# A change to a kernel

A Trainium2 kernel in raw Bass. Each change is traced through the code before it is run; then its result is given, and at the end why.

## The inputs

From the reference program:

~~~python
kernel_name = 'mk_vit_tower_d1_tok_img256_r4_7facf1'
~~~

The reference program's inputs, by name, type and shape:

~~~text
x: float32 [64, 64, 64, 3]
L0_tok_fc0_w: float32 [3, 32]
L0_tok_fc0_b: float32 [32]
L0_tok_sw0: float32 [32, 32, 20, 20]
L0_tok_cw0: float32 [32, 32]
L0_tok_cb0: float32 [32]
L0_tok_sw1: float32 [32, 32, 20, 20]
L0_tok_cw1: float32 [32, 32]
L0_tok_cb1: float32 [32]
L0_tok_sw2: float32 [32, 32, 20, 20]
L0_tok_cw2: float32 [32, 32]
L0_tok_cb2: float32 [32]
L0_tok_sw3: float32 [32, 32, 20, 20]
L0_tok_cw3: float32 [32, 32]
L0_tok_cb3: float32 [32]
L0_tok_fc1_w: float32 [32, 64]
L0_tok_fc1_b: float32 [64]
L0_tok_fc2_w: float32 [64, 1]
L0_tok_fc2_b: float32 [1]
L0_attn_Wq: float32 [64, 64]
L0_attn_bq: float32 [64]
L0_attn_Wk: float32 [64, 64]
L0_attn_bk: float32 [64]
L0_attn_Wv: float32 [64, 64]
L0_attn_bv: float32 [64]
L0_attn_Wo: float32 [64, 64]
L0_attn_bo: float32 [64]
L0_ffn_gate_w: float32 [64, 16]
L0_ffn_gate_b: float32 [16]
L0_ffn_w1: float32 [16, 64, 128]
L0_ffn_b1: float32 [16, 128]
L0_ffn_w2: float32 [16, 128, 64]
L0_ffn_b2: float32 [16, 64]
L0_ffn_gamma: float32 [64]
L0_ffn_beta: float32 [64]
~~~

## The kernel

This version passes the check below. Parts that the changes do not touch are left out, as marked.

~~~python
import numpy as np
import concourse.bass as bass
from concourse import mybir
from contextlib import ExitStack
IMAGES, H, W, C, MODES, LAYERS = 64, 64, 64, 32, 20, 4
GROUPS = 2
GI = IMAGES // GROUPS
Q = 4
QUADS = GI // Q
WL = W // 2
KH4, KHH = 4, MODES // 4
KHP = 32
SPEC = KHH * MODES * 2
MIXN = 10
MIXS = KHH * MODES // MIXN
MF = MIXN * 2 * GI
F1F = 64
TOK, D, E, F = IMAGES * H, 64, 16, 128
CH = 1024
CT = CH // 128
HALF = 512
EXPERT_STEPS = (CH // HALF) * E
STEPS = {"pe": 13, "act": 13, "dve": 62}
PLACE = {"var1": 5, "n1": 7, "k": 8, "sub": 13, "p0": 17, "p": 18, "o": 19, "h2": 20, "var2": 25, "n2_hl": 29,
         "diff": 35, "g": 50, "var3": 57}
EPS = 1e-5
assert GROUPS <= 2
def dft_constants():
# ... lines 29 to 31 left out
    cw, sw, chh, shh = np.cos(ang_w), np.sin(ang_w), np.cos(ang_h), np.sin(ang_h)
# ... lines 33 to 40 left out
    for a in range(2):
        c, s = cw[a * WL:(a + 1) * WL], sw[a * WL:(a + 1) * WL]
        fw[a, 0, :, :, 0], fw[a, 1, :, :, 0] = c, s
        fw[a, 0, :, :, 1], fw[a, 1, :, :, 1] = -s, c
        iw[0::2, a, 0], iw[1::2, a, 0] = twice * c.T, -twice * s.T
        iw[0::2, a, 1], iw[1::2, a, 1] = twice * s.T, twice * c.T
    iw3 = np.concatenate([iw.reshape(40, 128)] * 3 + [np.zeros((8, 128))])
    row = np.arange(128)[:, None]
    parts = [fh.reshape(128, 128), ih.reshape(128, 128), iw3, np.eye(128), fw.reshape(128, 40), row // 40 == 2, row // 40 < 2]
    return (np.concatenate(parts, 1) * np.array([0.125] * 384 + [1.0] * 128 + [0.125] * 40 + [1.0] * 2)).astype(np.float32)
def token_tower(nc, x_rows, x_cols, dft, mix_w, conv_w, conv_b, fc0_w, fc0_spec, fc1_w, fc1_b, fc2_w, fc2_b, h_dram):
    f32, f32r = mybir.dt.float32, mybir.dt.float32r
    ALU, ACT, AX = mybir.AluOpType, mybir.ActivationFunctionType, mybir.AxisListType
    ds = bass.ds
    with ExitStack() as ctx:
        def sb(name, shape, dt=f32):
            return ctx.enter_context(nc.sbuf_tensor(name, shape, dt))
        def sem(name):
            return ctx.enter_context(nc.semaphore(name))
        stored_b = sb("stored_b", [128, GI, 1024])
        spec = sb("spec", [128, KHH * MODES, 2, GI])
        mix_slot = [sb(f"mix_slot{u}", [128, MIXN, 128]) for u in range(2)]
        stage_b = [sb(f"stage_b{u}", [128, 8, 128]) for u in range(2)]
        stage_t = sb("stage_t", [128, KHH, 3, 40], f32r)
        pix = sb("pix", [128, 8, C, 4])
        y_sb = sb("y_sb", [128, KHP, C])
        u_sb = sb("u_sb", [128, 8, C, 4])
        tt_sb = sb("tt_sb", [120, MODES, C], f32r)
        inv_w3 = sb("inv_w3", [120, 128], f32r)
        consts = sb("consts", [128, 554])
        fwd_h, inv_h, inv_w = consts[:, 0:128], consts[:, 128:256], consts[0:120, 256:384]
        in_low, in_high = consts[0:120, 552:553], consts[0:120, 553:554]
        ident, fwd_w = consts[:, 384:512], consts[:, 512:552]
        conv_sb = sb("conv_sb", [128, LAYERS, 128])
# ... lines 75 to 91 left out
        ps = ctx.enter_context(nc.psum_tensor("ps", [128, 8, 512], f32))
        x_ps, y_ps, u_ps, t_ps = ps[:, 0:2], ps[:, 2:4], ps[:, 4:6], ps[:, 6:8]
        s_ps = ps[:, 2, 0:SPEC]
        yx_ps, sx_ps = ps[:, 2, 0:Q * 96], ps[0:3 * MODES, 3, 0:Q * 40]
        h_ps = ps[0:8, 0, :]
        ld_const = sem("ld_const")
        init_done, inv_w_cut = sem("init_done"), sem("inv_w_cut")
        ld_x = [sem(f"ld_x{u}") for u in range(2)]
        ld_mix = [sem(f"ld_mix{u}") for u in range(2)]
        pe_x, pe_bt, pe_y, pe_s = sem("pe_x"), sem("pe_bt"), sem("pe_y"), sem("pe_s")
        pe_tt, pe_u, pe_mix, pe_fc1, pe_fc2 = sem("pe_tt"), sem("pe_u"), sem("pe_mix"), sem("pe_fc1"), sem("pe_fc2")
        act_pix, act_b, act_mix, act_g = sem("act_pix"), sem("act_b"), sem("act_mix"), sem("act_g")
        dve_tt, dve_u, dve_y = sem("dve_tt"), sem("dve_u"), sem("dve_y")
        dve_s, dve_mix, dve_cb, dve_h = sem("dve_s"), sem("dve_mix"), sem("dve_cb"), sem("dve_h")
        ld_lift = sem("ld_lift")
        pe_yx, pe_sx, pe_lift, pe_b0 = sem("pe_yx"), sem("pe_sx"), sem("pe_lift"), sem("pe_b0")
        dve_yx, dve_sx, dve_lift, dve_bias, act_b0 = sem("dve_yx"), sem("dve_sx"), sem("dve_lift"), sem("dve_bias"), sem("act_b0")
        pool_b, dve_high, dve_t = sem("pool_b"), sem("dve_high"), sem("dve_t")
        st_h = [sem(f"st_h{u}") for u in range(2)]
        counted = [pe_yx, pe_sx, pe_lift, pe_b0, dve_yx, dve_sx, dve_lift, act_b0, pe_x, pe_bt, pe_y, pe_s, pe_tt, pe_u, pe_mix, pe_fc1, pe_fc2, act_pix, act_b, act_mix, act_g,
                   dve_tt, dve_u, dve_y, dve_s, dve_mix, dve_cb, dve_h, pool_b, dve_high, dve_t, *st_h]
        passed = sem("passed")
        def after(eng, s, n):
            eng.wait_ge(s, n + 1)
        block = ctx.enter_context(nc.Block())
        def image_loop(eng, body):
            body(0, None, 0, True, False)
            with eng.Fori(0, (GI - 2) // 2) as p:
                for k in range(2):
                    body(p * 2 + (1 + k), p * 2 + k, (1 + k) % 2, False, False)
            body(GI - 1, GI - 2, (GI - 1) % 2, False, True)
        NCONST = 7
        @block.sync
        def _(sp):
            for s in counted:
                sp.sem_inc(s, 1)
            for dst, src in ((consts[:, :], dft), (conv_sb[:, :, :], conv_w),
                             (convb_raw[:, :], conv_b), (fc1_sb[:, :, :], fc1_w), (fc1b_sb[:, :], fc1_b),
                             (fc2_sb[:, :, :], fc2_w), (fc2b_sb[:, :], fc2_b.to_broadcast([8, 1]))):
                sp.dma_start(dst, src).then_inc(ld_const, 16)
            def load_x(q, u, free):
                after(sp, pe_lift, free)
                sp.dma_start(x_a[u], x_rows[ds(q, 1)].rearrange("q p f -> p (q f)")).then_inc(ld_x[u], 16)
                sp.dma_start(x_b[u], x_cols[ds(q, 1)].rearrange("q p f -> p (q f)")).then_inc(ld_x[u], 16)
            def load_mix(s, u, free):
                after(sp, pe_mix, free)
                sp.dma_start(mix_slot[u][:, :, :].rearrange("p m o -> p (m o)"),
                             mix_w[ds(s, 1)].rearrange("s p f -> p (s f)")).then_inc(ld_mix[u], 16)
            with sp.Fori(0, GROUPS) as g:
                after(sp, pe_x, g * LAYERS * GI)
                after(sp, pe_bt, g * LAYERS * GI)
                q0 = g * QUADS
                load_x(q0, 0, q0)
                sp.dma_start(fc0_sb, fc0_w).then_inc(ld_lift, 16)
                sp.dma_start(lift_sb, fc0_spec).then_inc(ld_lift, 16)
                load_x(q0 + 1, 1, q0)
                with sp.Fori(0, QUADS // 2 - 1) as p:
                    for u in range(2):
                        load_x(q0 + p * 2 + 2 + u, u, q0 + p * 2 + u + 1)
                steps = LAYERS * MIXS
                load_mix(0, 0, g * (steps - 1))
                load_mix(1, 1, g * steps)
                with sp.Fori(0, steps // 2 - 1) as p:
                    for u in range(2):
                        load_mix(p * 2 + 2 + u, u, g * steps + p * 2 + 1 + u)
                with sp.Fori(0, GI // 2) as p:
                    for u in range(2):
                        m = g * GI + p * 2 + u
                        after(sp, dve_h, m + 1)
                        sp.dma_start(h_dram[ds(m, 1)].rearrange("m (r c) h -> (m r) (c h)", r=8),
                                     h_row[:, u, :]).then_inc(st_h[u], 16)
            for u in range(2):
                after(sp, st_h[u], 16 * IMAGES // 2)
        @block.gpsimd
        def _(gp):
            with gp.Fori(0, GROUPS) as g:
                with gp.Fori(0, LAYERS) as layer:
                    xbase = (g * LAYERS + layer) * GI
                    after(gp, act_b, xbase)
                    after(gp, act_b0, (g + 1) * QUADS * 8)
                    def stage(i, u, reads):
                        if reads is not None:
                            after(gp, pe_x, reads)
                        gp.sem_inc(passed, 1)
                        gp.tensor_copy(stage_b[u][:, :, :].rearrange("p a b -> p (a b)"),
                                       stored_b[:, ds(i, 1), :].rearrange("p a b -> p (a b)")).then_inc(pool_b, 1)
                    stage(0, 0, None)
                    stage(1, 1, None)
                    with gp.Fori(0, GI // 2 - 1) as p:
                        for u in range(2):
                            stage(p * 2 + 2 + u, u, xbase + p * 2 + u + 1)
        @block.tensor
        def _(pe):
            mm = pe.matmul
            a_flat = pix[:, :, :, :].rearrange("p (a b) c w -> p a (b c w)", a=2)
            pe.wait_ge(ld_const, 16 * NCONST)
            pe.wait_ge(init_done, 1)
            pe.wait_ge(inv_w_cut, 4)
            def transpose_pixels(n):
                after(pe, act_pix, n + 1)
                for b in range(8):
                    src = pix[:, b, :, :].rearrange("p c w -> p (c w)")
                    last = pe.transpose(t_ps[:, b // 4, (b % 4) * 128:(b % 4 + 1) * 128], src, ident)
                last.then_inc(pe_bt, 1)
            def forward_h(f):
                after(pe, dve_s, f)
                for a in range(2):
                    last = mm(y_ps[:, a, :], fwd_h, a_flat[:, a, :], start=True, stop=True)
                last.then_inc(pe_y, 1)
            def forward_w(f):
                after(pe, dve_y, f + 1)
                y = y_sb[:, :, :].rearrange("p k c -> p (k c)")
                for k in range(KHH):
                    last = mm(s_ps[:, k * 40:(k + 1) * 40], y[:, k * 128:(k + 1) * 128], fwd_w, start=True, stop=True)
                last.then_inc(pe_s, 1)
            def transpose_spec(v, n_before):
                after(pe, dve_t, v + 1)
                after(pe, act_b, n_before)
                pe.sem_inc(passed, 1)
                for k in range(KHH):
                    last = pe.transpose(t_ps[0:120, k // 4, (k % 4) * 128:(k % 4 + 1) * 128],
                                        stage_t[:, k, :, :].rearrange("p a b -> p (a b)").bitcast(f32), ident)
                last.then_inc(pe_tt, 1)
            def inverse_w(v):
                after(pe, dve_tt, v + 1)
                after(pe, dve_u, v)
                t = tt_sb[:, :, :].rearrange("p k o -> p (k o)")
                mm(u_ps[:, 0, :], inv_w3[:, :], t[:, 0:512], start=True, stop=True)
                mm(u_ps[:, 1, 0:128], inv_w3[:, :], t[:, 512:640], start=True, stop=True).then_inc(pe_u, 1)
            def conv_inverse_h(layer, u, v):
                after(pe, pool_b, v + 1)
                after(pe, dve_u, v + 1)
                wc = conv_sb[:, ds(layer, 1), :].rearrange("p a b -> p (a b)")
                uf = u_sb[:, :, :, :].rearrange("p (a b) o w -> p a (b o w)", a=2)
                for a in range(2):
                    mm(x_ps[:, a, :], inv_h, uf[:, a, :], start=True, stop=False, skip_group_check=True)
                    for b in range(4):
                        last = mm(x_ps[:, a, b * 128:(b + 1) * 128], stage_b[u][:, a * 4 + b, :], wc, start=False, stop=(b == 3), skip_group_check=True)
                last.then_inc(pe_x, 1)
            def mix(g, layer):
                gl = g * LAYERS + layer
                after(pe, dve_s, (g * (LAYERS - 1) + layer) * GI)
                after(pe, dve_lift, (g + 1) * QUADS)
                after(pe, act_b, (g * LAYERS + layer) * GI)
                after(pe, act_b0, (g + 1) * QUADS * 8)
                pe.sem_inc(passed, 1)
                with pe.Fori(0, MIXS // 2) as p:
                    for u, dst in ((0, (x_ps, y_ps)), (1, (t_ps, u_ps))):
                        done = gl * (MIXS // 2) + p
                        pe.wait_ge(ld_mix[u], done * 16 + 16)
                        after(pe, (dve_mix, act_mix)[u], done)
                        for m in range(MIXN):
                            src = spec[:, ds((p * 2 + u) * MIXN + m, 1), :, :].rearrange("p a r i -> p (a r i)")
                            for k in range(2):
                                o = dst[k][0:64].rearrange("p a b -> p (a b)")[:, m * 2 * GI:(m + 1) * 2 * GI]
                                last = mm(o, mix_slot[u][:, m, k * 64:(k + 1) * 64], src, start=True, stop=True)
                        last.then_inc(pe_mix, 1)
                done = (gl + 1) * (MIXS // 2)
                after(pe, dve_mix, done)
                after(pe, act_mix, done)
            with pe.Fori(0, GROUPS) as g:
                after(pe, act_b, g * LAYERS * GI)
                pe.wait_ge(ld_lift, g * 32 + 32)
                pe.sem_inc(passed, 1)
                def quad(q, loads, u):
                    pe.wait_ge(ld_x[u], loads)
                    pe.sem_inc(passed, 1)
                    mm(yx_ps, fwd_h, x_a[u], start=True, stop=True).then_inc(pe_yx, 1)
                    def fc0(b):
                        after(pe, act_b0, q * 8 + max(b - 1, 0))
                        pe.sem_inc(passed, 1)
                        mm(x_ps[:, b % 2, :], fc0_sb[:, b * 128:(b + 1) * 128], x_b[u], start=True, stop=True).then_inc(pe_b0, 1)
                    for b in range(4):
                        fc0(b)
# ... lines 266 to 268 left out
                    for i in range(Q):
                        last = mm(sx_ps[:, i * 40:(i + 1) * 40], yx_sb[:, i * 96:i * 96 + 3 * MODES], fwd_w,
                                  start=True, stop=True, skip_group_check=True)
                    last.then_inc(pe_sx, 1)
                    for b in range(4, 8):
                        fc0(b)
# ... lines 275 to 277 left out
                    for k in range(KHH):
                        last = mm(t_ps[:, k // 3, k % 3 * 160:(k % 3 + 1) * 160], lift_sb[:, k * 128:(k + 1) * 128], sx_sb,
                                  start=True, stop=True, skip_group_check=True)
                    last.then_inc(pe_lift, 1)
                with pe.Fori(0, QUADS // 2) as p:
                    for u in range(2):
# ... lines 284 to 289 left out
                    def layer_pass(i, prev, u, first, last):
                        v, f = v0 + i, f0 + i
                        conv_inverse_h(layer, u, v)
                        if not last:
                            transpose_spec(v + 1, v)
                        if not first:
                            forward_w(f - 1)
                        if not last:
                            inverse_w(v + 1)
                        transpose_pixels(v)
                        forward_h(f)
# ... lines 301 to 306 left out
                def fc1(m, c):
                    if c >= 2:
                        after(pe, act_g, m * 4 + c - 1)
                    mm(y_ps[:, c % 2, :], fc1_sb[:, c % 2, :], b_last[:, (c // 2) * 512:(c // 2 + 1) * 512],
                       start=True, stop=True).then_inc(pe_fc1, 1)
                def fc2(m, c):
                    after(pe, act_g, m * 4 + c + 1)
                    mm(h_ps, fc2_sb[:, c, :], g_sb[:, c % 2, :], start=c == 0, stop=c == 3).then_inc(pe_fc2, 1)
                def head(m, n, pixels, between):
                    after(pe, act_b, n + 1)
                    fc1(m, 0)
                    fc1(m, 1)
                    between()
                    after(pe, act_pix, pixels)
                    fc2(m, 0)
                    fc1(m, 2)
                    fc2(m, 1)
                    fc1(m, 3)
                    fc2(m, 2)
                    fc2(m, 3)
                def last_pass(i, prev, u, first, last):
                    v = v0 + i
                    after(pe, dve_h, g * GI + (0 if prev is None else prev))
                    conv_inverse_h(LAYERS - 1, u, v)
                    if not last:
                        transpose_spec(v + 1, v)
                    next_w = (lambda: None) if last else (lambda: inverse_w(v + 1))
                    if first:
                        next_w()
                    else:
                        head(g * GI + prev, v0 + prev, v + 1, next_w)
                    transpose_pixels(v)
# ... lines 339 to 343 left out
        def _(act):
            pix_f = pix[:, :, :, :].rearrange("p a c w -> p (a c w)")
            x_f = x_ps.rearrange("p a b -> p (a b)")
            t_f = t_ps.rearrange("p a b -> p (a b)")
            def to_pixels(n, func):
                after(act, pe_x, n + 1)
                after(act, pe_bt, n)
                act.activation(pix_f, x_f, func).then_inc(act_pix, 1)
            def store_b(n, dst):
                after(act, pe_bt, n + 1)
                act.activation(dst, t_f, ACT.Copy).then_inc(act_b, 1)
            with act.Fori(0, GROUPS) as g:
                def stored(i):
                    return stored_b[:, ds(i, 1), :].rearrange("p a b -> p (a b)")
                with act.Fori(0, QUADS) as q:
                    for b in range(8):
                        after(act, pe_b0, (g * QUADS + q) * 8 + b + 1)
                        act.activation(stored_b[:, ds(q * Q, Q), b * 128:(b + 1) * 128],
                                       x_ps[:, b % 2, :].rearrange("p (i f) -> p i f", i=Q), ACT.Copy).then_inc(act_b0, 1)
                def mix_evac(layer):
                    with act.Fori(0, MIXS // 2) as p:
                        gl = g * LAYERS + layer
                        after(act, pe_mix, gl * MIXS + p * 2 + 2)
                        for k, src in enumerate((t_ps, u_ps)):
                            dst = spec[k * 64:(k + 1) * 64, ds((p * 2 + 1) * MIXN, MIXN), :, :].rearrange("p m r i -> p (m r i)")
                            last = act.activation(dst, src[0:64].rearrange("p a b -> p (a b)")[:, 0:MF], ACT.Copy)
                        last.then_inc(act_mix, 1)
                with act.Fori(0, LAYERS - 1) as layer:
                    mix_evac(layer)
                    def layer_pass(i, prev, u, first, last):
                        after(act, pe_y, (g * (LAYERS - 1) + layer) * GI + i)
                        to_pixels((g * LAYERS + layer) * GI + i, ACT.Gelu)
                        store_b((g * LAYERS + layer) * GI + i, stored(i))
                    image_loop(act, layer_pass)
                mix_evac(LAYERS - 1)
                def head(m):
                    for c in range(4):
                        after(act, pe_fc1, m * 4 + c + 1)
                        after(act, pe_fc2, m * 4 + c - 1 if c >= 2 else m * 4)
                        act.activation(g_sb[:, c % 2, :], y_ps[:, c % 2, :], ACT.Gelu, bias=fc1b_sb[:, :]).then_inc(act_g, 1)
                def last_pass(i, prev, u, first, last):
                    n = (g * LAYERS + LAYERS - 1) * GI + i
                    to_pixels(n, ACT.Gelu)
                    if not first:
                        head(g * GI + prev)
                    store_b(n, b_last)
                image_loop(act, last_pass)
                head(g * GI + GI - 1)
        @block.vector
        def _(dve):
            dve.memset(u_ps, 0.0).then_inc(init_done, 1)
            dve.wait_ge(ld_const, 16 * NCONST)
            dve.tensor_scalar(convb_sb[:, :], convb_raw[:, :], float(H * W) ** 0.5, None, ALU.mult).then_inc(dve_cb, 1)
            after(dve, dve_cb, 1)
            dve.wait_ge(init_done, 1)
            rounded, rest, low = (spec[0:120, 2 * k:2 * k + 2, :, :].rearrange("p a b c -> p (a b c)") for k in range(3))
            rounded = rounded.bitcast(f32r)
            dve.tensor_copy(rounded, inv_w).then_inc(inv_w_cut, 1)
            dve.wait_ge(inv_w_cut, 1)
            dve.tensor_tensor(rest, inv_w, rounded.bitcast(f32), ALU.subtract).then_inc(inv_w_cut, 1)
            dve.wait_ge(inv_w_cut, 2)
            dve.tensor_scalar(low, rest, in_low, None, ALU.mult).then_inc(inv_w_cut, 1)
            dve.wait_ge(inv_w_cut, 3)
            dve.scalar_tensor_tensor(inv_w3[:, :], rounded.bitcast(f32), in_high, low, ALU.mult, ALU.add).then_inc(inv_w_cut, 1)
            dve.wait_ge(inv_w_cut, 4)
            def stage_spec(v, i):
                after(dve, pe_tt, v)
                src = spec[:, :, :, ds(i, 1)].rearrange("p (a k) r c -> p a (k r c)", a=KHH)
                for part in (0, 2):
                    dve.tensor_copy(stage_t[:, :, part, :], src).then_inc(dve_high, 1)
                after(dve, dve_high, 2 * v + 2)
                dve.tensor_tensor(stage_t[:, :, 1, :], src, stage_t[:, :, 0, :].bitcast(f32), ALU.subtract).then_inc(dve_t, 1)
            def copy_tt(v):
                after(dve, pe_tt, v + 1)
                after(dve, pe_u, v)
                dve.tensor_copy(tt_sb[:, :, :].rearrange("p k o -> p (k o)"),
                                t_ps[0:120].rearrange("p a b -> p (a b)")[:, 0:640]).then_inc(dve_tt, 1)
            def turn_u(v, n):
                after(dve, pe_u, v + 1)
                after(dve, pe_x, n)
                src = u_ps.rearrange("p a (k o) -> p o (a k)", o=C)
                dve.transpose(u_sb[:, :, :, :].rearrange("p b o w -> p o b w"), src).then_inc(dve_u, 1)
            def turn_y(f):
                after(dve, pe_y, f + 1)
                after(dve, pe_s, f)
                src = y_ps.rearrange("p a (b c w) -> p c (a b) w", b=4, w=4)
                dve.transpose(y_sb[:, :, :].rearrange("p k c -> p c k"), src).then_inc(dve_y, 1)
            def keep_spec(f, i):
                after(dve, pe_s, f + 1)
                dve.tensor_copy(spec[:, :, :, ds(i, 1)].rearrange("p a b c -> p (a b c)"), s_ps).then_inc(dve_s, 1)
            with dve.Fori(0, GROUPS) as g:
                for rows, cols, v in ((slice(0, 97), slice(0, Q * 40), 0.0), (slice(96, 97), slice(0, Q * 40, 40), float(H * W) ** 0.5)):
                    dve.memset(sx_sb[rows, cols], v).then_inc(dve_bias, 1)
                    dve.wait_ge(dve_bias, g * 2 + (1 if v == 0.0 else 2))
                dve.sem_inc(passed, 1)
                with dve.Fori(0, QUADS) as p:
                    q = g * QUADS + p
                    after(dve, pe_yx, q + 1)
                    after(dve, pe_sx, q)
                    for i in range(Q):
                        last = dve.transpose(yx_sb[:, i * 96:(i + 1) * 96].rearrange("p (k m) -> p m k", m=3),
                                             yx_ps[:, i * 96:(i + 1) * 96].rearrange("p (m w) -> p m w", w=WL))
                    last.then_inc(dve_yx, 1)
                    after(dve, pe_sx, q + 1)
                    after(dve, pe_lift, q)
                    dve.tensor_copy(sx_sb[0:3 * MODES, :], sx_ps).then_inc(dve_sx, 1)
                    after(dve, pe_lift, q + 1)
                    for k, n in ((0, 3), (3, 2)):
                        last = dve.tensor_copy(
                            spec[:, k * MODES:(k + n) * MODES, :, ds(p * Q, Q)].rearrange("p (a k) r i -> p a i (k r)", a=n),
                            t_ps[:, k // 3, 0:n * 160].rearrange("p (a i m) -> p a i m", a=n, i=Q))
                    last.then_inc(dve_lift, 1)
                def mix_evac(layer):
                    gl = g * LAYERS + layer
                    with dve.Fori(0, MIXS // 2) as p:
                        after(dve, pe_mix, gl * MIXS + p * 2 + 1)
                        for k, src in enumerate((x_ps, y_ps)):
                            dst = spec[k * 64:(k + 1) * 64, ds((p * 2) * MIXN, MIXN), :, :].rearrange("p m r i -> p (m r i)")
                            last = dve.tensor_copy(dst, src[0:64].rearrange("p a b -> p (a b)")[:, 0:MF])
                        last.then_inc(dve_mix, 1)
                    after(dve, dve_mix, (gl + 1) * (MIXS // 2))
                    mode0 = spec[0:C, 0, 0, :]
                    dve.tensor_tensor(mode0, mode0, convb_sb[:, ds(layer, 1)].to_broadcast([C, GI]), ALU.add).then_inc(dve_cb, 1)
                    after(dve, dve_cb, gl + 2)
                    after(dve, act_mix, (gl + 1) * (MIXS // 2))
                with dve.Fori(0, LAYERS - 1) as layer:
                    mix_evac(layer)
                    v0, f0 = (g * LAYERS + layer) * GI, (g * (LAYERS - 1) + layer) * GI
                    stage_spec(v0, 0)
                    copy_tt(v0)
                    turn_u(v0, v0)
                    def layer_pass(i, prev, u, first, last):
                        if not last:
                            stage_spec(v0 + i + 1, i + 1)
                            copy_tt(v0 + i + 1)
                        if not first:
                            keep_spec(f0 + i - 1, i - 1)
                        if not last:
                            turn_u(v0 + i + 1, v0 + i + 1)
                        turn_y(f0 + i)
                    image_loop(dve, layer_pass)
                    keep_spec(f0 + GI - 1, GI - 1)
                mix_evac(LAYERS - 1)
                v0 = (g * LAYERS + LAYERS - 1) * GI
                stage_spec(v0, 0)
                copy_tt(v0)
                turn_u(v0, v0)
                def keep_h(m, u):
                    after(dve, pe_fc2, (m + 1) * 4)
                    after(dve, st_h[u], (m - u) * 8)
                    dve.tensor_scalar(h_row[:, u, :], h_ps, fc2b_sb[:, :], None, ALU.add).then_inc(dve_h, 1)
                def last_pass(i, prev, u, first, last):
                    if not last:
                        stage_spec(v0 + i + 1, i + 1)
                        copy_tt(v0 + i + 1)
                        turn_u(v0 + i + 1, v0 + i + 1)
                    if not first:
                        keep_h(g * GI + prev, 1 - u)
                image_loop(dve, last_pass)
                keep_h(g * GI + GI - 1, (GI - 1) % 2)
def attention_and_experts(nc, h_dram, attn_w, moe_w1, moe_b1, moe_w2, moe_b2, gate_w, gate_b, selector, eye,
                          column_order, ln_gb, out):
    f32, f32r, u32 = mybir.dt.float32, mybir.dt.float32r, mybir.dt.uint32
    ALU, ACT, AX = mybir.AluOpType, mybir.ActivationFunctionType, mybir.AxisListType
    ds = bass.ds
    with ExitStack() as ctx:
        def sb(name, shape, dt=f32):
            return ctx.enter_context(nc.sbuf_tensor(name, shape, dt))
        def sem(name):
            return ctx.enter_context(nc.semaphore(name))
# ... lines 514 to 566 left out
        bank = ctx.enter_context(nc.psum_tensor("bank", [128, 8, 512], f32))
# ... lines 568 to 573 left out
        counted = [st_out]
        tail_passed = sem("tail_passed")
        NATTN, NMOE = 4, 7
# ... lines 577 to 579 left out
        UP_BANK, GATE_BANK = (0, 1, 6), (2, 3, 7)
        HT = CT // 2
        TILES = [range(s * HT, (s + 1) * HT) for s in range(2)]
        PART = [slice(s * HT, (s + 1) * HT) for s in range(2)]
        COLS = [slice(s * HALF, (s + 1) * HALF) for s in range(2)]
        def whole(t):
            names = " ".join("abc"[:len(t.shape) - 1])
            return t[tuple([slice(None)] * len(t.shape))].rearrange(f"p {names} -> p ({names})") if len(t.shape) > 2 else t[:, :]
        @block.sync
        def _(sp):
            for s in counted:
                sp.sem_inc(s, 1)
            def load(c):
                sp.dma_start(h_in[:, :].rearrange("w (b h) -> w b h", h=H),
                             h_dram[ds(c * (CH // H), CH // H)].rearrange("b w h -> w b h")).then_inc(ld_tok, 16)
            out_rows = out.rearrange("b h w -> (b h) w").rearrange("(c t p) w -> c p t w", t=CT, p=128)
            load(0)
            for dst, src in ((ident[:, :], eye), (order[:, :], column_order), (attn_sb[:, :], attn_w),
                             (gb_sb[:, :, :], ln_gb.rearrange("(o a) d -> o a d", o=1).to_broadcast([128, 2, D]))):
                sp.dma_start(dst, src).then_inc(ld_attn, 16)
            for dst, src in moe_loads:
                sp.dma_start(whole(dst), src).then_inc(ld_moe, 16)
            def store(c):
                for s in range(2):
                    sp.wait_ge(t_dve[s], STEPS["dve"] * (c + 1))
                sp.dma_start(out_rows[ds(c, 1)].rearrange("c p t w -> p (c t) w"), tok_o[:, :, :]).then_inc(st_out, 16)
            with sp.Fori(0, TOK // CH - 1) as c:
                for s in range(2):
                    sp.wait_ge(t_pe[s], c * STEPS["pe"] + 1)
                load(c + 1)
                store(c)
            store(TOK // CH - 1)
            sp.wait_ge(st_out, 1 + 16 * (TOK // CH))
        @block.gpsimd
        def _(gp):
            gp.iota(iota_u[:, :], pattern=[[1, E]], base=0, channel_multiplier=0).then_inc(tail_init, 1)
            gp.wait_ge(ld_moe, 16 * NMOE)
            gp.tensor_copy(whole(sel), whole(sel_raw)).then_inc(weights_cut, 1)
            gp.tensor_copy(b2_hl[:, 0, :], b2_raw[:, :]).then_inc(weights_cut, 1)
            gp.tensor_copy(whole(w1_h), whole(w1_raw)).then_inc(weights_cut, 1)
            gp.tensor_copy(w2_hl[:, :, 0, :], w2_raw[:, :, :]).then_inc(weights_cut, 1)
            gp.wait_ge(weights_cut, 4)
            gp.tensor_tensor(b2_hl[:, 1, :], b2_raw[:, :], b2_hl[:, 0, :].bitcast(f32), ALU.subtract).then_inc(weights_cut, 1)
            gp.tensor_tensor(whole(w1_l), whole(w1_raw), whole(w1_h).bitcast(f32), ALU.subtract).then_inc(weights_cut, 1)
            gp.tensor_tensor(w2_hl[:, :, 1, :], w2_raw[:, :, :], w2_hl[:, :, 0, :].bitcast(f32),
                             ALU.subtract).then_inc(weights_cut, 1)
        @block.tensor
        def _(pe):
# ... lines 628 to 630 left out
            with pe.Fori(0, TOK // CH) as c:
                def when(s, k, total):
                    pe.wait_ge(s, c * total + k)
                nd, na, steps = STEPS["dve"], STEPS["act"], EXPERT_STEPS
                def cols(t):
                    return slice(t % HT * 128, (t % HT + 1) * 128)
                def tok(t):
                    return slice(t * 128, (t + 1) * 128)
# ... lines 639 to 707 left out
                def up(k):
                    half, e = k // E, k % E
                    toks = slice(half * HALF, (half + 1) * HALF)
                    if k >= 3:
                        pe.wait_ge(relu_done, c * steps + k - 2)
                    mm(bank[:, UP_BANK[k % 3], :], w1_h[:, e, :], x_hl[:, toks], start=True, stop=False)
                    mm(bank[:, UP_BANK[k % 3], :], w1_l[:, e, :], x_hl[:, toks], start=False, stop=True)
# ... lines 715 to 717 left out
                    if k >= 3:
                        pe.wait_ge(gated_done, c * steps + k - 2)
                    mm(bank[:, GATE_BANK[k % 3], :], sel[:, e, :], gate_t[:, toks], start=True, stop=True).then_inc(up_done, 1)
                def down(k):
                    half, e = k // E, k % E
                    z = bank[:, 4 + half, :]
                    if e == 0:
                        mm(z, b2_hl[:, :, :].rearrange("p a d -> p (a d)"), gate_t[:, half * HALF:(half + 1) * HALF],
                           start=True, stop=False)
                    w2 = w2_hl[:, e, :, :].rearrange("p a d -> p (a d)")
                    pe.wait_ge(high_done, c * steps + k + 1)
                    mm(z, w2, gated_h[k % 3][:, :], start=False, stop=False)
                    pe.wait_ge(low_done, c * steps + k + 1)
                    mm(z, w2, gated_l[k % 3][:, :], start=False, stop=e == E - 1).then_inc(down_done, 1)
                up(0)
# ... lines 733 to 744 left out
        def _(act):
            act.wait_ge(ld_moe, 16 * NMOE)
            with act.Fori(0, TOK // CH) as c:
                def when(s, k, total):
                    act.wait_ge(s, c * total + k)
                npe, nd, steps = STEPS["pe"], STEPS["dve"], EXPERT_STEPS
                def flat(v):
                    return v.rearrange("p a b -> p (a b)")
                def root(name):
                    for s in range(2):
                        when(t_dve[s], PLACE[name], nd)
                        act.activation(stat[:, 4, PART[s]], stat[:, 3, PART[s]], ACT.Sqrt).then_inc(t_act[s], 1)
                def copy(dst, src, step):
                    for s in range(2):
                        when(t_pe[s], step, npe)
                        act.activation(dst(s), src(s), ACT.Copy).then_inc(t_act[s], 1)
                copy(lambda s: flat(tok_h[:, PART[s], :]), lambda s: bank[:, 4 + s, 0:HT * D], 1)
                root("var1")
                copy(lambda s: xt[0:D, COLS[s]], lambda s: bank[0:D, s, :], 2)
                copy(lambda s: q_t[:, COLS[s]], lambda s: bank[0:D, 2 + s, :], 3)
                copy(lambda s: flat(v_sb[:, PART[s], :]), lambda s: bank[:, 6 + s, 0:HT * 66], 5)
                for s in range(2):
                    when(t_dve[s], PLACE["sub"], nd)
                    act.activation(flat(score[:, PART[s], :]), flat(score[:, PART[s], :]), ACT.Exp,
                                   scale=float(D) ** -0.5).then_inc(t_act[s], 1)
                copy(lambda s: flat(prob_t[:, PART[s], :]), lambda s: bank[:, 2 + s, :], 7)
                root("var2")
                copy(lambda s: x_hl[:, COLS[s]], lambda s: bank[:, s, :], 10)
                for s in range(2):
                    when(t_dve[s], PLACE["diff"], nd)
                    act.activation(stat[:, 8, PART[s]], stat[:, 7, PART[s]], ACT.Exp).then_inc(t_act[s], 1)
                copy(lambda s: gate_t[:, COLS[s]], lambda s: bank[0:2 * E, 4 + s, :], 12)
                def rectify(k):
                    act.wait_ge(up_done, c * steps + k + 1)
                    if k >= 3:
                        act.wait_ge(gated_done, c * steps + k - 2)
                    act.activation(relu[k % 3][:, :], bank[:, UP_BANK[k % 3], :], ACT.Relu,
                                   bias=b1_sb[:, k % E:k % E + 1]).then_inc(relu_done, 1)
                def high(k):
                    act.wait_ge(gated_done, c * steps + k + 1)
                    if k >= 3:
                        act.wait_ge(down_done, c * steps + k - 2)
                    act.activation(gated_h[k % 3][:, :], gated[k % 3][:, :], ACT.Copy).then_inc(high_done, 1)
                rectify(0)
                rectify(1)
                for k in range(steps):
                    if k + 2 < steps:
                        rectify(k + 2)
                    high(k)
                act.wait_ge(down_done, c * steps + steps)
                for s in range(2):
                    act.activation(z_sb[:, COLS[s]], bank[:, 4 + s, :], ACT.Copy).then_inc(t_act[s], 1)
                root("var3")
        @block.vector
        def _(dve):
# ... lines 800 to 806 left out
            with dve.Fori(0, TOK // CH) as c:
                nd, npe, na, steps = STEPS["dve"], STEPS["pe"], STEPS["act"], EXPERT_STEPS
                count = [0, 0]
                def settled(s):
                    dve.wait_ge(t_dve[s], c * nd + count[s])
                def done(s, ins, name=None):
                    count[s] += 1
                    assert name is None or PLACE[name] == count[s], (name, count)
                    ins.then_inc(t_dve[s], 1)
                def when(s, k, total):
                    dve.wait_ge(s, c * total + k)
                def row(s, k):
                    return stat[:, k, PART[s]]
                def wide(v, n=D):
                    return v.unsqueeze(2).to_broadcast([128, HT, n])
                def tiles(s, b):
                    return bank[:, b + s, 0:HT * D].rearrange("p (t d) -> p t d", t=HT)
# ... lines 824 to 941 left out
                def weigh(k):
                    dve.wait_ge(relu_done, c * steps + k + 1)
                    if k >= 3:
                        dve.wait_ge(high_done, c * steps + k - 2)
                        dve.wait_ge(low_done, c * steps + k - 2)
                    dve.tensor_tensor(gated[k % 3][:, :], relu[k % 3][:, :], bank[:, GATE_BANK[k % 3], :],
                                      ALU.mult).then_inc(gated_done, 1)
                def low(k):
                    dve.wait_ge(high_done, c * steps + k + 1)
                    if k >= 3:
                        dve.wait_ge(down_done, c * steps + k - 2)
                    dve.tensor_tensor(gated_l[k % 3][:, :], gated[k % 3][:, :], gated_h[k % 3][:, :].bitcast(f32),
                                      ALU.subtract).then_inc(low_done, 1)
# ... lines 955 to 959 left out
                def z(s):
                    return bank[:, s, :].rearrange("p (t a d) -> p t a d", t=HT, a=2)
# ... lines 962 to 981 left out
def kernel(**inputs):
    import numpy as _np
    import concourse.bacc as _bacc
    from concourse import mybir as _mybir
    from concourse.bass_utils import run_bass_kernel_spmd as _run
    a = {k: _np.asarray(v) for k, v in inputs.items()}
    f = _np.float32
    tok, at, ff = "L0_tok_", "L0_attn_", "L0_ffn_"
    w4 = _np.arange(4)
    xq = a["x"].reshape(IMAGES // Q, Q, H, 2, WL, 3)
    x_rows = xq.transpose(0, 3, 2, 1, 5, 4).reshape(IMAGES // Q, 128, Q * 96)
    x_cols = _np.ones((IMAGES // Q, 97, Q * 128), f)
    x_cols[:, 0:96] = xq.transpose(0, 4, 5, 1, 3, 2).reshape(IMAGES // Q, 96, Q * 128)
    mix = _np.zeros((LAYERS, KHH, MODES, 4, C, 4, C), f)
    conv = _np.zeros((C, 4, LAYERS, C, 4), f)
    for l in range(LAYERS):
        sw = a[f"{tok}sw{l}"].reshape(C, C, KHH, 4, MODES)
        for q in range(4):
            mix[l, :, :, q, :, q, :] = sw[:, :, :, q, :].transpose(2, 3, 0, 1)
            conv[:, q, l, :, q] = a[f"{tok}cw{l}"].T
    mix = mix.reshape(LAYERS * MIXS, MIXN, 128, 128).transpose(0, 2, 1, 3).reshape(LAYERS * MIXS, 128, MIXN * 128)
    convb = _np.stack([a[f"{tok}cb{l}"] for l in range(LAYERS)], 1)
    fc0 = _np.zeros((97, 8, C, 4), f)
    for w in range(WL):
        fc0[3 * w:3 * w + 3, w // 4, :, w % 4] = a[tok + "fc0_w"]
    fc0[96] = a[tok + "fc0_b"][None, :, None]
    fc0s = _np.zeros((97, KHH, 4, C), f)
    for kh in range(MODES):
        fc0s[3 * kh:3 * kh + 3, kh // 4, kh % 4] = a[tok + "fc0_w"]
    fc0s[96, 0, 0] = a[tok + "fc0_b"]
    fc1 = _np.zeros((C, 4, 2, 2, F1F), f)
    for j in range(2):
        for q in range(2):
            fc1[:, 2 * j + q, j, q, :] = a[tok + "fc1_w"]
    fc1b = _np.concatenate([a[tok + "fc1_b"]] * 2).reshape(128, 1)
    fc2 = _np.zeros((2, F1F, 4, 4, 2), f)
    for q in range(2):
        for c in range(4):
            fc2[q, :, c, c, q] = a[tok + "fc2_w"][:, 0]
    def below(w, b):
        return _np.concatenate([w, b.reshape(1, -1)], 0)
    wq, bq, wk, bk = a[at + "Wq"], a[at + "bq"], a[at + "Wk"], a[at + "bk"]
    attn = _np.concatenate([below(wq.T, bq), below(wk.T, bk), below(a[at + "Wv"].T, a[at + "bv"]),
                            below(wq[0:1].T, bq[0:1]), below(wk[0:1].T, bk[0:1]),
                            below(a[at + "Wo"].T, a[at + "bo"])], 1)
    w1 = a[ff + "w1"].transpose(1, 0, 2).reshape(D, E * F)
    w2 = a[ff + "w2"].transpose(1, 0, 2).reshape(F, E * D)
    sel = _np.tile(_np.eye(E, dtype=f), (2, 1))[:, :, None].repeat(128, 2).reshape(2 * E, E * 128)
# ... lines 1030 to 1041 left out
    for name, v in arrays.items():
        v = _np.ascontiguousarray(v)
        feed[f"in_{name}"] = v
        args.append(nc.dram_tensor(f"in_{name}", v.shape, _mybir.dt.from_np(v.dtype), kind="ExternalInput").ap())
    out = nc.dram_tensor("out_h", (IMAGES, H, W), _mybir.dt.float32, kind="ExternalOutput").ap()
    h_dram = nc.dram_tensor("h_tokens", (IMAGES, H, W), _mybir.dt.float32, kind="Internal").ap()
# ... lines 1048 to 1052 left out
~~~

## The check

Each version is built for the chip and then run in the instruction-level simulator with its race detector on. The run must end, and the outputs must be finite and agree with the reference within bounds. A version can fail by a data race, a semaphore race, a deadlock, NaN or inf, wrong values, a read of memory that it has not written, or a refusal by the build. The simulator fills memory that was never written with NaN and refuses most reads of bytes that still belong to an earlier tile.

## Change 1, to the kernel above

~~~diff
--- before.py
+++ after.py
@@ -59,6 +59,7 @@
             return ctx.enter_context(nc.semaphore(name))
         stored_b = sb("stored_b", [128, GI, 1024])
         spec = sb("spec", [128, KHH * MODES, 2, GI])
+        mix_in = [sb(f"mix_in{u}", [128, MIXN, C]) for u in range(2)]
         mix_slot = [sb(f"mix_slot{u}", [128, MIXN, 128]) for u in range(2)]
         stage_b = [sb(f"stage_b{u}", [128, 8, 128]) for u in range(2)]
         stage_t = sb("stage_t", [128, KHH, 3, 40], f32r)
@@ -104,11 +105,12 @@
         dve_tt, dve_u, dve_y = sem("dve_tt"), sem("dve_u"), sem("dve_y")
         dve_s, dve_mix, dve_cb, dve_h = sem("dve_s"), sem("dve_mix"), sem("dve_cb"), sem("dve_h")
         ld_lift = sem("ld_lift")
+        dve_spread, pool_spread = sem("dve_spread"), sem("pool_spread")
         pe_yx, pe_sx, pe_lift, pe_b0 = sem("pe_yx"), sem("pe_sx"), sem("pe_lift"), sem("pe_b0")
         dve_yx, dve_sx, dve_lift, dve_bias, act_b0 = sem("dve_yx"), sem("dve_sx"), sem("dve_lift"), sem("dve_bias"), sem("act_b0")
         pool_b, dve_high, dve_t = sem("pool_b"), sem("dve_high"), sem("dve_t")
         st_h = [sem(f"st_h{u}") for u in range(2)]
-        counted = [pe_yx, pe_sx, pe_lift, pe_b0, dve_yx, dve_sx, dve_lift, act_b0, pe_x, pe_bt, pe_y, pe_s, pe_tt, pe_u, pe_mix, pe_fc1, pe_fc2, act_pix, act_b, act_mix, act_g,
+        counted = [dve_spread, pool_spread, pe_yx, pe_sx, pe_lift, pe_b0, dve_yx, dve_sx, dve_lift, act_b0, pe_x, pe_bt, pe_y, pe_s, pe_tt, pe_u, pe_mix, pe_fc1, pe_fc2, act_pix, act_b, act_mix, act_g,
                    dve_tt, dve_u, dve_y, dve_s, dve_mix, dve_cb, dve_h, pool_b, dve_high, dve_t, *st_h]
         passed = sem("passed")
         def after(eng, s, n):
@@ -121,6 +123,14 @@
                     body(p * 2 + (1 + k), p * 2 + k, (1 + k) % 2, False, False)
             body(GI - 1, GI - 2, (GI - 1) % 2, False, True)
         NCONST = 7
+        def spread(eng, blocks, done, gl, p, u):
+            eng.wait_ge(ld_mix[u], (gl * (MIXS // 2) + p) * 16 + 16)
+            after(eng, pe_mix, gl * MIXS + p * 2 if isinstance(p, int) and p == 0 else gl * MIXS + p * 2 + u - 1)
+            eng.sem_inc(passed, 1)
+            for q in blocks:
+                rows = slice(q * C, (q + 1) * C)
+                last = eng.tensor_copy(mix_slot[u][rows, :, rows], mix_in[u][rows, :, :])
+            last.then_inc(done, 1)
         @block.sync
         def _(sp):
             for s in counted:
@@ -134,8 +144,9 @@
                 sp.dma_start(x_a[u], x_rows[ds(q, 1)].rearrange("q p f -> p (q f)")).then_inc(ld_x[u], 16)
                 sp.dma_start(x_b[u], x_cols[ds(q, 1)].rearrange("q p f -> p (q f)")).then_inc(ld_x[u], 16)
             def load_mix(s, u, free):
-                after(sp, pe_mix, free)
-                sp.dma_start(mix_slot[u][:, :, :].rearrange("p m o -> p (m o)"),
+                after(sp, dve_spread, free)
+                after(sp, pool_spread, free)
+                sp.dma_start(mix_in[u][:, :, :].rearrange("p m o -> p (m o)"),
                              mix_w[ds(s, 1)].rearrange("s p f -> p (s f)")).then_inc(ld_mix[u], 16)
             with sp.Fori(0, GROUPS) as g:
                 after(sp, pe_x, g * LAYERS * GI)
@@ -145,12 +156,12 @@
                 sp.dma_start(fc0_sb, fc0_w).then_inc(ld_lift, 16)
                 sp.dma_start(lift_sb, fc0_spec).then_inc(ld_lift, 16)
                 load_x(q0 + 1, 1, q0)
+                steps = LAYERS * MIXS
+                load_mix(0, 0, g * (steps - 1))
+                load_mix(1, 1, g * steps)
                 with sp.Fori(0, QUADS // 2 - 1) as p:
                     for u in range(2):
                         load_x(q0 + p * 2 + 2 + u, u, q0 + p * 2 + u + 1)
-                steps = LAYERS * MIXS
-                load_mix(0, 0, g * (steps - 1))
-                load_mix(1, 1, g * steps)
                 with sp.Fori(0, steps // 2 - 1) as p:
                     for u in range(2):
                         load_mix(p * 2 + 2 + u, u, g * steps + p * 2 + 1 + u)
@@ -164,11 +175,19 @@
                 after(sp, st_h[u], 16 * IMAGES // 2)
         @block.gpsimd
         def _(gp):
+            gp.wait_ge(init_done, 3)
             with gp.Fori(0, GROUPS) as g:
                 with gp.Fori(0, LAYERS) as layer:
+                    after(gp, pool_b, (g * LAYERS + layer) * GI)
+                    for u in range(2):
+                        spread(gp, (3,), pool_spread, g * LAYERS + layer, 0, u)
+                    with gp.Fori(1, MIXS // 2) as p:
+                        for u in range(2):
+                            spread(gp, (3,), pool_spread, g * LAYERS + layer, p, u)
                     xbase = (g * LAYERS + layer) * GI
                     after(gp, act_b, xbase)
                     after(gp, act_b0, (g + 1) * QUADS * 8)
+                    after(gp, pool_spread, (g * LAYERS + layer + 1) * MIXS)
                     def stage(i, u, reads):
                         if reads is not None:
                             after(gp, pe_x, reads)
@@ -185,7 +204,7 @@
             mm = pe.matmul
             a_flat = pix[:, :, :, :].rearrange("p (a b) c w -> p a (b c w)", a=2)
             pe.wait_ge(ld_const, 16 * NCONST)
-            pe.wait_ge(init_done, 1)
+            pe.wait_ge(init_done, 3)
             pe.wait_ge(inv_w_cut, 4)
             def transpose_pixels(n):
                 after(pe, act_pix, n + 1)
@@ -238,7 +257,8 @@
                 with pe.Fori(0, MIXS // 2) as p:
                     for u, dst in ((0, (x_ps, y_ps)), (1, (t_ps, u_ps))):
                         done = gl * (MIXS // 2) + p
-                        pe.wait_ge(ld_mix[u], done * 16 + 16)
+                        after(pe, dve_spread, gl * MIXS + p * 2 + u + 1)
+                        after(pe, pool_spread, gl * MIXS + p * 2 + u + 1)
                         after(pe, (dve_mix, act_mix)[u], done)
                         for m in range(MIXN):
                             src = spec[:, ds((p * 2 + u) * MIXN + m, 1), :, :].rearrange("p a r i -> p (a r i)")
@@ -395,7 +415,9 @@
             dve.wait_ge(ld_const, 16 * NCONST)
             dve.tensor_scalar(convb_sb[:, :], convb_raw[:, :], float(H * W) ** 0.5, None, ALU.mult).then_inc(dve_cb, 1)
             after(dve, dve_cb, 1)
-            dve.wait_ge(init_done, 1)
+            for u in range(2):
+                dve.memset(mix_slot[u][:, :, :], 0.0).then_inc(init_done, 1)
+            dve.wait_ge(init_done, 3)
             rounded, rest, low = (spec[0:120, 2 * k:2 * k + 2, :, :].rearrange("p a b c -> p (a b c)") for k in range(3))
             rounded = rounded.bitcast(f32r)
             dve.tensor_copy(rounded, inv_w).then_inc(inv_w_cut, 1)
@@ -436,6 +458,8 @@
                     dve.memset(sx_sb[rows, cols], v).then_inc(dve_bias, 1)
                     dve.wait_ge(dve_bias, g * 2 + (1 if v == 0.0 else 2))
                 dve.sem_inc(passed, 1)
+                for u in range(2):
+                    spread(dve, range(3), dve_spread, g * LAYERS, 0, u)
                 with dve.Fori(0, QUADS) as p:
                     q = g * QUADS + p
                     after(dve, pe_yx, q + 1)
@@ -455,12 +479,17 @@
                     last.then_inc(dve_lift, 1)
                 def mix_evac(layer):
                     gl = g * LAYERS + layer
-                    with dve.Fori(0, MIXS // 2) as p:
+                    def keep(p):
                         after(dve, pe_mix, gl * MIXS + p * 2 + 1)
                         for k, src in enumerate((x_ps, y_ps)):
                             dst = spec[k * 64:(k + 1) * 64, ds((p * 2) * MIXN, MIXN), :, :].rearrange("p m r i -> p (m r i)")
                             last = dve.tensor_copy(dst, src[0:64].rearrange("p a b -> p (a b)")[:, 0:MF])
                         last.then_inc(dve_mix, 1)
+                    with dve.Fori(0, MIXS // 2 - 1) as p:
+                        spread(dve, range(3), dve_spread, gl, p + 1, 0)
+                        keep(p)
+                        spread(dve, range(3), dve_spread, gl, p + 1, 1)
+                    keep(MIXS // 2 - 1)
                     after(dve, dve_mix, (gl + 1) * (MIXS // 2))
                     mode0 = spec[0:C, 0, 0, :]
                     dve.tensor_tensor(mode0, mode0, convb_sb[:, ds(layer, 1)].to_broadcast([C, GI]), ALU.add).then_inc(dve_cb, 1)
@@ -480,6 +509,9 @@
                             keep_spec(f0 + i - 1, i - 1)
                         if not last:
                             turn_u(v0 + i + 1, v0 + i + 1)
+                        else:
+                            for k in range(2):
+                                spread(dve, range(3), dve_spread, g * LAYERS + layer + 1, 0, k)
                         turn_y(f0 + i)
                     image_loop(dve, layer_pass)
                     keep_spec(f0 + GI - 1, GI - 1)
@@ -992,14 +1024,14 @@
     x_rows = xq.transpose(0, 3, 2, 1, 5, 4).reshape(IMAGES // Q, 128, Q * 96)
     x_cols = _np.ones((IMAGES // Q, 97, Q * 128), f)
     x_cols[:, 0:96] = xq.transpose(0, 4, 5, 1, 3, 2).reshape(IMAGES // Q, 96, Q * 128)
-    mix = _np.zeros((LAYERS, KHH, MODES, 4, C, 4, C), f)
+    mix = _np.zeros((LAYERS, KHH, MODES, 4, C, C), f)
     conv = _np.zeros((C, 4, LAYERS, C, 4), f)
     for l in range(LAYERS):
         sw = a[f"{tok}sw{l}"].reshape(C, C, KHH, 4, MODES)
         for q in range(4):
-            mix[l, :, :, q, :, q, :] = sw[:, :, :, q, :].transpose(2, 3, 0, 1)
+            mix[l, :, :, q] = sw[:, :, :, q, :].transpose(2, 3, 0, 1)
             conv[:, q, l, :, q] = a[f"{tok}cw{l}"].T
-    mix = mix.reshape(LAYERS * MIXS, MIXN, 128, 128).transpose(0, 2, 1, 3).reshape(LAYERS * MIXS, 128, MIXN * 128)
+    mix = mix.reshape(LAYERS * MIXS, MIXN, 128, C).transpose(0, 2, 1, 3).reshape(LAYERS * MIXS, 128, MIXN * C)
     convb = _np.stack([a[f"{tok}cb{l}"] for l in range(LAYERS)], 1)
     fc0 = _np.zeros((97, 8, C, 4), f)
     for w in range(WL):
~~~

### Trace

1. Hunks in order.
   - New SBUF `mix_in[0..1]`, [128, 10, 32].
   - New semaphores `dve_spread`, `pool_spread`, placed first in `counted`.
   - Helper `spread`: copies diagonal blocks from `mix_in[u]` to `mix_slot[u]`.
   - SP: `load_mix` targets `mix_in`, waits on the two spread semaphores, and its first two calls move before the `load_x` loop.
   - Pool: waits `init_done` 3 and spreads block 3 (partitions 96-127) ahead of staging.
   - PE: waits `init_done` 3; `mix` waits on the spread semaphores in place of `ld_mix`.
   - DVE: zeroes both `mix_slot`s; spreads blocks 0-2 at group start, inside `mix_evac`, and in the last image pass.
   - Host: `mix` becomes compact, 32 columns per row.

2. Constants: MIXS = 5·20/10 = 10, so 5 trips per layer, `steps` = 40 per group, 80 in all. Step S = gl·10 + 2p + u uses slot u.

3. Does the host layout match? `sw[:, :, :, q, :].transpose(2, 3, 0, 1)` is (KHH, MODES, Cin, Cout), exactly the shape of `mix[l, :, :, q]`. After `reshape(LAYERS * MIXS, MIXN, 128, C)` the partition is q·32+cin and the column is cout. `mix_slot[u][rows, :, rows] = mix_in[u][rows, :, :]` has [32, 10, 32] on both sides and rebuilds block q at rows and columns q·32. The old form put the same values there, with zeros elsewhere. The DMA row is 320 floats on both sides.

4. Are the zeros and blocks present before the first read? DVE memsets both slots with `init_done` going to 3, then `dve.wait_ge(init_done, 3)`. Pool has `gp.wait_ge(init_done, 3)`; PE likewise. All three increments come from DVE and every wait asks for the total, so no partial count is ambiguous. Off-diagonal bytes are not rewritten by any printed line.

5. Could an alias in the left-out lines 75-91 dirty those zeros? `x_a`, `fc0_sb`, `lift_sb` and `b_last` are views or tensors not printed. The earlier `load_mix` wrote `mix_slot` while the last quads could still be reading lift buffers, so a lift alias there would have raced already. For `b_last` and `g_sb` this argument is weaker; the lines are left out and decide nothing here.

6. When is a `mix_slot` overwritten? PE's last use of slot u before step S is step S−2, which brings the count of `pe_mix` to S−1. For p ≥ 1 `spread` waits for gl·10 + 2p + u − 1 = S−1. For p = 0 it waits for gl·10, everything before the layer. Trips at gl = 0: p=1,u=0 waits 1 (step 0); p=1,u=1 waits 2; p=4,u=1 waits 8 (step 7 done, step 9 next). All are exact, and the `after` helper adds the initial 1.

7. When does PE read? Step S waits for both spread counts at S+1. DVE emits steps in the order 0, 1 (group start), then per trip p+1,0 and p+1,1: 2, 3, …, 9, thus 2 + 8 = 10 per layer. Layers 1-3 get their first two from the `else` branch of layers 0-2; layer 0 gets them at group start. Pool emits 2 + 4·2 = 10. The numbering agrees, including gl = 7: 80 at the end.
   The DVE increment sits on the third copy only. VectorE is strict FIFO per the Trainium skill's PSUM page, and its VectorE page says the next op starts only when the pipe has emptied, except that unheld instructions may start earlier; does that leave copies 0 and 1 unfinished? Their outputs start in quadrants 0, 32 and 64, so by that page's held rule each output differs from the previous W and the instruction is held until every earlier one is finished. The third copy's increment therefore covers all three.

8. `mix_in` reuse: load S+2 waits for both counts at g·40 + 2p + 1 + u, i.e. step S's spread. Group 1: `load_mix(0, 0, 39)` follows step 38, `load_mix(1, 1, 40)` follows step 39. Both readers have waited on `ld_mix[u]` before the next DMA on that semaphore is issued, so no two DMAs share it in flight. The wait value (gl·5+p)·16+16 is 16 for step 0, 336 for group 1's first load, 640 at the end; 20 loads per slot per group match. The DMA waits for all 16, as the DMA page requires.

9. Does the +1 by SP race with engine increments? `dve_spread` and `pool_spread` are incremented before `pe_mix` in `counted`, and a first spread needs both `pe_mix` ≥ 1 and a DMA issued after the whole list. Ordered. `passed` is never waited on.

10. Deadlock at group start? DVE spreads before the quads and needs loads 0 and 1. SP issues them after `load_x(q0+1, 1, q0)`, which needs only `pe_lift` = q0, met at g = 0 and, for g = 1, by group 0. Had they stayed after the `load_x` loop, SP would wait for lifts that need DVE; the move avoids that. For g = 1 SP first drains `dve_h` = 32, which DVE's final `keep_h` gives before its group loop returns.

11. Deadlock in the mix? PE step 2 needs `dve_spread` 3 (spread(1,0), after `pe_mix` 1) and `dve_mix` 1 (`keep(0)`, after `pe_mix` 1). PE step 3 needs spread(1,1), after `pe_mix` 2, plus `act_mix` 1. Step 1 needs nothing from `keep(0)`. The last trip: `keep(4)` waits for `pe_mix` 9, then the layer ends. Five `dve_mix` increments remain. Pool's last spread waits for 8, with PE needing it only for step 9.

12. Deadlock at a layer end? DVE's `else` waits for loads 10 and 11, which need both spread counts at 9 and 10; Pool finished its ten before staging the layer. Pool spreads the next layer after its 32 stages, gated by `pool_b` gl·32. Pool's staging still waits for `act_b` and `act_b0` before its first copy, so those waits are moved and not lost. PE's lost `ld_mix` wait is covered through the copies.

13. Overlaps: in the spread copies Pool writes partitions 96-127, DVE 0-95, so these copies of the two never touch one byte. GpSimd touches SBUF only. Successive Pool spreads stay in the same core's partitions, so the cross-core staleness rule is not met.

14. Space: growth is 2·10·32·4 = 2560 B per partition; the total cannot be formed with lines 75-91 left out. Two more semaphores are a small addition.

15. Weighing: no fault is established. The riskiest new access is Pool and DVE overwriting `mix_slot[u]` under PE's matmuls, closed by `after(eng, pe_mix, … + u - 1)` with PE's paired waits. Residual doubt lies in unprinted aliases and the space total. The forecast is a pass.

Verdict before the run: it passes the check (chance of passing: 84 in 100).

### Result

The version passed the check.

## Why change 1 passed

A near version failed with a data race:

~~~text
RaceCondition: Serialization hazard (Pool instruction with Q7 core 0 reading SBUF partitions 96-111 then Pool instruction with Q7 core 6 reading SBUF partitions 96-111): the earlier instruction is Pool instruction #14 and engine Pool is only synchronized with Pool instructions through #12 when the current instruction issues; two Q7 cores both reading, or both writing, the same 16 SBUF partitions at the same time can corrupt data and hang the Pool engine (seen on trn2 hardware). Make the Pool engine wait for the earlier instruction's completion before it issues the current one.
Earlier instruction:
[cut]
~~~

From that version to this one:

~~~diff
--- before.py
+++ after.py
@@ -179,4 +179,5 @@
             with gp.Fori(0, GROUPS) as g:
                 with gp.Fori(0, LAYERS) as layer:
+                    after(gp, pool_b, (g * LAYERS + layer) * GI)
                     for u in range(2):
                         spread(gp, (3,), pool_spread, g * LAYERS + layer, 0, u)
@@ -187,4 +188,5 @@
                     after(gp, act_b, xbase)
                     after(gp, act_b0, (g + 1) * QUADS * 8)
+                    after(gp, pool_spread, (g * LAYERS + layer + 1) * MIXS)
                     def stage(i, u, reads):
                         if reads is not None:
~~~

The easiest break is on Pool, between the new spread copies and the staging copies. `spread(gp, (3,), ...)` has operands on partitions 96 to 127. Q7 cores are counted from the operand's start partition, so core 0 reads 96-111. `stage` copies `stored_b` over all 128 partitions, so there core 6 reads 96-111.

The deciding rule comes from the message: two Q7 cores both reading, or both writing, the same 16 partitions at once can corrupt data and hang Pool. The printed `act_b` and `act_b0` waits do not name the completion of the spreads.

The near version failed with core 0 first and core 6 second. The pair is likely the tenth spread and `stage(0, 0, None)`. The tenth spread's own wait is `pe_mix` at 8, which PE gives after spread eight, fitting "only synchronized ... through #12" against #14.

`after(gp, pool_spread, (g * LAYERS + layer + 1) * MIXS)` makes all ten spreads of the layer finish before staging. The reverse order, a layer's last stages followed by the next layer's spreads, is held by `after(gp, pool_b, (g * LAYERS + layer) * GI)`. A version lacking only the `pool_b` line is not shown here.

The trace in hindsight. The forecast was right, but the trace did not close the main risk. Steps 6, 7, 11 and 12 carried it, closing buffer reuse and deadlock.

One detail of step 7 is false: a first copy (q = 0) that follows `keep_spec`, whose output also starts at partition 0, does not differ from the previous W; the conclusion holds, because copies 1 and 2 do differ, so the third is held. Step 13 is incomplete: "Successive Pool spreads stay in the same core's partitions" holds between spreads, but spread against `stage` puts cores 0 and 6 on 96-111, and it tested stale reads only. Step 12 mentions the `pool_b` wait for deadlock alone; no step discusses the added `pool_spread` wait before staging. Step 15 names the `mix_slot` overwrite as riskiest and so misses this pair.

Steps 5 and 14 left open aliases and space in left-out lines; the pass settles both for the build and the simulator, not for the chip.

To carry over. When a Pool instruction with operands starting at a nonzero partition is added beside full-width Pool copies, count the Q7 cores from each operand's start, and check for a wait on the earlier instruction's completion in both orders where different cores meet on the same 16 partitions.
